# A change to a kernel

A Trainium2 kernel in Tile for eight cores. Each change is traced through the code before it is run; then its result is given, and at the end why.

## The inputs

From the reference program:

~~~python
kernel_name = 'mk_flamingo_gated_d1_seqx_r8_032073'
~~~

The reference program's inputs, by name, type and shape, before any split over the cores:

~~~text
x: bfloat16 [32, 64, 512]
ctx_4096: bfloat16 [32, 64, 512]
mask_BxSxS2_ff0: bfloat16 [32, 64, 64]
g_xattn: bfloat16 [1]
g_ffn: bfloat16 [1]
L0_xattn_wq: bfloat16 [512, 4096]
L0_xattn_wk: bfloat16 [512, 1024]
L0_xattn_wv: bfloat16 [512, 1024]
L0_xattn_wo: bfloat16 [4096, 512]
L0_ffn_route_w: bfloat16 [8, 512]
L0_ffn_A: bfloat16 [8, 16, 512]
L0_ffn_Bw: bfloat16 [8, 512, 16]
~~~

## The kernel

This version passes the check below.

~~~python
import math
import ml_dtypes
import numpy as np
import concourse.tile as tile
from concourse import mybir
from concourse.libnrt import (
    PhysicalAddress,
    get_dma_mask_from_physical,
    logical_to_physical_core_id,
)
BF = mybir.dt.bfloat16
F32 = mybir.dt.float32
ALU = mybir.AluOpType
ACTF = mybir.ActivationFunctionType
AX = mybir.AxisListType
SHARD = ("core_a", "core_b", "hbm")
EPS = 1e-5
NARM = 512
def input_shard_spec():
    return {
        "x": (SHARD, None, None),
        "ctx_4096": (SHARD, None, None),
        "mask_BxSxS2_ff0": (SHARD, None, None),
    }
def _tables():
    d, n = 128, 64
    inv = 1.0 / 10000.0 ** (np.arange(0, d, 2, dtype=np.float32) / d)
    ang = np.arange(n, dtype=np.float32)[None, :] * inv[:, None].astype(np.float32)
    cos = np.concatenate([np.cos(ang), np.cos(ang)], 0)
    sin = np.concatenate([np.sin(ang), np.sin(ang)], 0)
    sgn = np.concatenate([-np.ones((64, 1)), np.ones((64, 1))], 0)
    sc = 1.0 / math.sqrt(d)
    cols = [cos * sc, -sin * sgn * sc, cos, sin * sgn]
    return np.concatenate(cols, 1).astype(ml_dtypes.bfloat16)
def kernel(tc: tile.TileContext, ins: dict, outs: list) -> None:
    nc = tc.nc
    x, ctx, mask = ins["x"], ins["ctx_4096"], ins["mask_BxSxS2_ff0"]
    wq, wk, wv, wo = (ins["L0_xattn_" + n] for n in ("wq", "wk", "wv", "wo"))
    route, A, Bw = ins["L0_ffn_route_w"], ins["L0_ffn_A"], ins["L0_ffn_Bw"]
    out = outs[0]
    tab_d = nc.inline_tensor(_tables(), name="rope_tables")
    from contextlib import ExitStack
    with ExitStack() as es:
        const = es.enter_context(tc.tile_pool(name="const", bufs=1))
        wts = es.enter_context(tc.tile_pool(name="wts", bufs=1))
        work = es.enter_context(tc.tile_pool(name="work", bufs=3))
        es.enter_context(
            tc.manual_schedule(
                engines={
                    mybir.EngineType.PE,
                    mybir.EngineType.Activation,
                    mybir.EngineType.DVE,
                    mybir.EngineType.SP,
                }
            )
        )
        accp = es.enter_context(tc.psum_pool(name="accp", bufs=1))
        ps = es.enter_context(tc.psum_pool(name="ps", bufs=6))
        def bank(dt=F32):
            return ps.tile([128, 2048 // mybir.dt.size(dt)], dt, tag="w", name="w")
        zero = const.tile([128, 512], BF, name="zero")
        nc.vector.memset(zero[:], 0.0)
        ident_t = const.tile([128, 128], BF, name="ident")
        nc.gpsimd.memset(ident_t[:], 0.0)
        nc.gpsimd.affine_select(
            out=ident_t[:],
            in_=ident_t[:],
            compare_op=ALU.not_equal,
            fill=1.0,
            base=0,
            pattern=[[-1, 128]],
            channel_multiplier=1,
        )
        ident = ident_t[:]
        epst = const.tile([128, 1], F32, name="epst")
        nc.gpsimd.memset(epst[:], EPS)
        mhalf = const.tile([128, 1], F32, name="mhalf")
        nc.gpsimd.memset(mhalf[:], -0.5)
        ctx_t = [const.tile([128, 512], BF, name=f"ctx{t}") for t in range(2)]
        x_t = [const.tile([128, 512], BF, name=f"x{t}") for t in range(2)]
        cf = ctx[:, :, :].rearrange("b s d -> (b s) d")
        xf = x[:, :, :].rearrange("b s d -> (b s) d")
        wk_c = [wts.tile([128, 1024], BF, name=f"wk{c}") for c in range(4)]
        wv_c = [wts.tile([128, 1024], BF, name=f"wv{c}") for c in range(4)]
        wq_g = [wts.tile([128, 4, 512], BF, name=f"wq{g}") for g in range(8)]
        wo_g = [wts.tile([128, 4, 512], BF, name=f"wo{g}") for g in range(8)]
        tab = const.tile([128, 256], BF, name="tab")
        cq, sq, ck, sk = (tab[:, 64 * i : 64 + 64 * i] for i in range(4))
        gx = const.tile([128, 2], BF, name="gx")
        mk = const.tile([128, 4, 64], BF, name="mk")
        a_sb = const.tile([128, 512], BF, name="a_sb")
        r_sb = const.tile([8, 512], BF, name="r_sb")
        b_sb = const.tile([128, 4, 8, 16], BF, name="b_sb")
        nc.sync.dma_start(out=ctx_t[0][:], in_=cf[0:128, :])
        nc.scalar.dma_start(out=ctx_t[1][:], in_=cf[128:256, :])
        for c in range(4):
            nc.sync.dma_start(out=wk_c[c][:], in_=wk[c * 128 : (c + 1) * 128, :])
        nc.scalar.dma_start(out=tab[:], in_=tab_d[:, :])
        nc.scalar.dma_start(out=gx[:, 0:1], in_=ins["g_xattn"][None, :].to_broadcast([128, 1]))
        nc.scalar.dma_start(out=gx[:, 1:2], in_=ins["g_ffn"][None, :].to_broadcast([128, 1]))
        for t in range(2):
            nc.sync.dma_start(out=x_t[t][:], in_=xf[t * 128 : (t + 1) * 128, :])
        for c in range(4):
            nc.sync.dma_start(out=wv_c[c][:], in_=wv[c * 128 : (c + 1) * 128, :])
        wqv = wq[:, :].rearrange("(c p) n -> p c n", p=128)
        def load_wq(g, lo=0, hi=512):
            nc.sync.dma_start(
                out=wq_g[g][:, :, lo:hi], in_=wqv[:, :, g * 512 + lo : g * 512 + hi]
            )
        def load_wo(g):
            nc.sync.dma_start(
                out=wo_g[g][:],
                in_=wo[g * 512 : (g + 1) * 512, :].rearrange("(h p) n -> p h n", p=128),
            )
        load_wq(0, 0, 256)
        load_wq(0, 256, 512)
        load_wq(1)
        mr = mask[:, :, :].rearrange("b q k -> q b k")
        nc.sync.dma_start(out=mk[0:64], in_=mr)
        nc.sync.dma_start(out=mk[64:128], in_=mr)
        load_wq(2)
        load_wq(3)
        load_wq(4)
        load_wq(5)
        load_wq(6)
        load_wo(0)
        load_wq(7)
        for g in range(1, 6):
            load_wo(g)
        nc.sync.dma_start(out=a_sb[:], in_=A[:, :, :].rearrange("e r d -> (e r) d"))
        nc.sync.dma_start(out=r_sb[:], in_=route[:, :])
        for c in range(4):
            nc.sync.dma_start(
                out=b_sb[:, c],
                in_=Bw[:, c * 128 : (c + 1) * 128, :].rearrange("e o r -> o e r"),
            )
        load_wo(6)
        load_wo(7)
        tg = const.tile([128, 2], F32, name="tg")
        nc.scalar.activation(tg[:], gx[:], ACTF.Tanh)
        def warm(n):
            wps = bank()
            for _ in range(n):
                nc.tensor.matmul(wps[:], zero[:, 0:128], zero[:], start=True, stop=True)
        xn_pt = []
        def transpose_in(srcs, dst, copies=True):
            for t in range(2):
                pt = bank(BF)
                xn_pt.append(pt)
                for c in range(4):
                    nc.tensor.transpose(
                        pt[:, c * 128 : (c + 1) * 128], srcs[t][:, c * 128 : (c + 1) * 128], ident
                    )
                if copies:
                    copy_t(t, pt, dst)
        def copy_t(t, pt, dst):
            nc.vector.tensor_copy(
                dst[:, :, t * 128 : (t + 1) * 128],
                pt[:, 0:512].rearrange("p (c n) -> p c n", c=4),
            )
        warm(5)
        ctxT = const.tile([128, 4, 256], BF, name="ctxT")
        transpose_in(ctx_t, ctxT)
        warm(3)
        kps = [bank() for _ in range(4)]
        for c in range(4):
            for g in range(8):
                nc.tensor.matmul(
                    kps[g // 2][:, (g % 2) * 256 : (g % 2) * 256 + 256],
                    wk_c[c][:, g * 128 : (g + 1) * 128],
                    ctxT[:, c, :],
                    start=(c == 0 and g % 2 == 0),
                    stop=(c == 3 and g % 2 == 1),
                )
        def stats(src, mv):
            st = work.tile([128, 6], F32, name="st")
            nc.vector.bn_stats(st[:], src)
            nc.vector.bn_aggr(mv[:], st[:])
        xn = [work.tile([128, 512], BF, name=f"xn{t}") for t in range(2)]
        mvs = [work.tile([128, 2], F32, name=f"mv{t}") for t in range(2)]
        for t in range(2):
            stats(x_t[t][:], mvs[t])
        rs1 = [work.tile([128, 1], F32, name=f"rs{t}") for t in range(2)]
        for t in range(2):
            nc.gpsimd.tensor_scalar(rs1[t][:], mvs[t][:, 1:2], EPS, None, op0=ALU.add)
            nc.gpsimd.tensor_tensor(rs1[t][:], rs1[t][:], mhalf[:], op=ALU.pow)
        kr = const.tile([128, 8, 256], BF, name="kr")
        kw = const.tile([128, 8, 256], BF, name="kw")
        def k_rope(i):
            k0 = work.tile([128, 8, 64], BF, name="k0")
            k1 = work.tile([128, 8, 64], BF, name="k1")
            src = kps[i][:].rearrange("p (a s) -> p a s", s=64)
            nc.scalar.copy(k0[:], src)
            nc.scalar.copy(k1[0:64], src[64:128])
            nc.scalar.copy(k1[64:128], src[0:64])
            nc.vector.tensor_mul(k0[:], k0[:], ck.unsqueeze(1).to_broadcast([128, 8, 64]))
            nc.vector.tensor_mul(k1[:], k1[:], sk.unsqueeze(1).to_broadcast([128, 8, 64]))
            dst = kr[:, 2 * i : 2 * i + 2].rearrange("p g (b s) -> p (g b) s", s=64)
            nc.vector.tensor_add(dst, k0[:], k1[:])
            nc.gpsimd.tensor_copy(kw[0:64, 2 * i : 2 * i + 2], kr[64:128, 2 * i : 2 * i + 2])
            nc.gpsimd.tensor_copy(kw[64:128, 2 * i : 2 * i + 2], kr[0:64, 2 * i : 2 * i + 2])
        k_rope(0)
        for t in range(2):
            nc.vector.tensor_scalar(
                xn[t][:], x_t[t][:], mvs[t][:, 0:1], rs1[t][:], op0=ALU.subtract, op1=ALU.mult
            )
        k_rope(1)
        v_sb = const.tile([128, 2, 1024], BF, name="v_sb")
        vps = [
            [accp.tile([128, 512], F32, tag=f"acc{t}", name=f"acc{t}"), bank()] for t in range(2)
        ]
        for c in range(4):
            for t in range(2):
                for n in range(2):
                    nc.tensor.matmul(
                        vps[t][n][:],
                        ctxT[:, c, t * 128 : (t + 1) * 128],
                        wv_c[c][:, n * 512 : (n + 1) * 512],
                        start=(c == 0),
                        stop=(c == 3),
                    )
            if c == 2:
                xnT = const.tile([128, 4, 256], BF, name="xnT")
                transpose_in(xn, xnT, copies=False)
        for t in range(2):
            copy_t(t, xn_pt[2 + t], xnT)
        k_rope(2)
        k_rope(3)
        attnT = [wts.tile([128, 4, 256], BF, name=f"at{g}") for g in range(8)]
        qa, qb, s_ps, pe_g, pn_g, pT_g, pt_g = {}, {}, {}, {}, {}, {}, {}
        sm_g = {}
        def q_proj(g, j):
            pq = bank()
            for hh in range(2):
                h = 2 * j + hh
                for c in range(4):
                    nc.tensor.matmul(
                        pq[:, hh * 256 : hh * 256 + 256],
                        wq_g[g][:, c, h * 128 : (h + 1) * 128],
                        xnT[:, c, :],
                        start=(c == 0),
                        stop=(c == 3),
                    )
            if j == 0:
                qa[g] = work.tile([128, 4, 4, 64], BF, name="qa")
                qb[g] = work.tile([128, 4, 4, 64], BF, name="qb")
            q0 = work.tile([128, 4, 2, 64], BF, name="q0")
            nc.scalar.copy(
                q0[:].rearrange("p b h s -> p h b s"),
                pq[:].rearrange("p (h b s) -> p h b s", h=2, s=64),
            )
            for tt, dst in ((cq, qa), (sq, qb)):
                nc.vector.tensor_mul(
                    dst[g][:, :, 2 * j : 2 * j + 2, :],
                    q0[:],
                    tt.unsqueeze(1).unsqueeze(1).to_broadcast([128, 4, 2, 64]),
                )
        def scores(g):
            s = bank()
            for p in range(2):
                for b in range(4):
                    o = s[:, (p * 4 + b) * 64 : (p * 4 + b) * 64 + 64]
                    for i, (qq, kk) in enumerate(((qa, kr), (qb, kw))):
                        nc.tensor.matmul(
                            o,
                            qq[g][:, b, 2 * p : 2 * p + 2, :].rearrange("p h s -> p (h s)"),
                            kk[:, g, b * 64 : (b + 1) * 64],
                            start=(i == 0),
                            stop=(i == 1),
                        )
            sm = sm_g[g] = work.tile([128, 8, 64], F32, name="sm")
            mx = work.tile([128, 8], F32, name="mx")
            nc.vector.tensor_add(
                sm[:].rearrange("p (a b) k -> p a (b k)", a=2),
                s[:].rearrange("p (a n) -> p a n", a=2),
                mk[:].rearrange("p b k -> p (b k)").unsqueeze(1).to_broadcast([128, 2, 256]),
            )
            nc.vector.tensor_reduce(mx[:], sm[:], axis=AX.X, op=ALU.max)
            nc.vector.tensor_tensor(
                sm[:], sm[:], mx[:].unsqueeze(2).to_broadcast([128, 8, 64]), op=ALU.subtract
            )
        def expo(g):
            pe = pe_g[g] = work.tile([128, 8, 64], BF, name="pe")
            nc.scalar.activation(pe[:], sm_g[g][:], ACTF.Exp)
        def norm_p(g):
            pe = pe_g[g]
            su = work.tile([128, 8], F32, name="su")
            nc.vector.tensor_reduce(su[:], pe[:], axis=AX.X, op=ALU.add)
            nc.vector.reciprocal(su[:], su[:])
            pn_g[g] = work.tile([128, 8, 64], BF, name="pn")
            nc.gpsimd.tensor_tensor(
                pn_g[g][:], pe[:], su[:].unsqueeze(2).to_broadcast([128, 8, 64]), op=ALU.mult
            )
        def p_trans(g):
            pt = bank(BF)
            pnf = pn_g[g][:].rearrange("p a k -> p (a k)")
            for p in range(2):
                for bp in range(2):
                    nc.tensor.transpose(
                        pt[:, (bp * 2 + p) * 128 : (bp * 2 + p) * 128 + 128],
                        pnf[:, (p * 2 + bp) * 128 : (p * 2 + bp) * 128 + 128],
                        ident,
                    )
            pT = pT_g[g] = work.tile([128, 2, 256], BF, name="pT")
            nc.scalar.copy(pT[:].rearrange("p a n -> p (a n)"), pt[:, 0:512])
        def attend(g):
            av = [bank() for _ in range(2)]
            for bp in range(2):
                for e in range(2):
                    r = slice(e * 64, e * 64 + 64)
                    nc.tensor.matmul(
                        av[e][:, bp * 256 : bp * 256 + 256],
                        v_sb[r, bp, g * 128 : (g + 1) * 128],
                        pT_g[g][r, bp, :],
                        start=True,
                        stop=True,
                    )
            dst = attnT[g][:].rearrange("p h (bp e s) -> p e bp h s", bp=2, e=2)
            for e in range(2):
                nc.scalar.copy(
                    dst[:, e], av[e][:].rearrange("p (bp h s) -> p bp h s", bp=2, h=4)
                )
        acc = [None, None]
        def o_proj(g, t):
            if g == 0:
                acc[t] = accp.tile([128, 512], F32, tag=f"acc{t}", name=f"acc{t}")
                nc.tensor.matmul(acc[t][:], ident, x_t[t][:], start=True, stop=False)
            for h in range(4):
                nc.tensor.matmul(
                    acc[t][:],
                    attnT[g][:, h, t * 128 : (t + 1) * 128],
                    wo_g[g][:, h, :],
                    start=False,
                    stop=(g == 7 and h == 3),
                )
        def v_copy(t, n):
            nc.scalar.activation(
                v_sb[:, t, n * 512 : (n + 1) * 512], vps[t][n][:], ACTF.Copy, scale=tg[:, 0:1]
            )
        for i in range(8):
            q_proj(i, 0)
            if i == 0:
                v_copy(0, 0)
                v_copy(1, 0)
            if i >= 2:
                expo(i - 2)
                norm_p(i - 2)
            if i >= 3:
                p_trans(i - 3)
            q_proj(i, 1)
            if i == 0:
                v_copy(0, 1)
                v_copy(1, 1)
            if i >= 1:
                scores(i - 1)
            if i >= 3:
                attend(i - 3)
            if i >= 5:
                o_proj(i - 5, 0)
                o_proj(i - 5, 1)
        expo(6)
        norm_p(6)
        scores(7)
        p_trans(5)
        o_proj(3, 0)
        attend(5)
        expo(7)
        norm_p(7)
        p_trans(6)
        o_proj(4, 0)
        attend(6)
        arT = const.tile([128, 4, 136], BF, name="arT")
        for w_ in (a_sb, r_sb):
            n_ = w_.shape[0]
            ws = work.tile([128, 6], F32, name="st")
            wm = work.tile([128, 2], F32, name="mvw")
            nc.vector.bn_stats(ws[0:n_], w_[:])
            nc.vector.bn_aggr(wm[0:n_], ws[0:n_])
            nc.vector.tensor_scalar(w_[:], w_[:], wm[0:n_, 0:1], None, op0=ALU.subtract)
        pa = bank(BF)
        for c in range(4):
            nc.tensor.transpose(
                pa[:, c * 136 : c * 136 + 128], a_sb[:, c * 128 : (c + 1) * 128], ident
            )
            nc.tensor.transpose(
                pa[:, c * 136 + 128 : c * 136 + 136],
                r_sb[:, c * 128 : (c + 1) * 128],
                ident[0:8, 0:8],
            )
        nc.vector.tensor_copy(arT[:].rearrange("p c n -> p (c n)"), pa[:, 0:544])
        bT = const.tile([128, 512], BF, name="bT")
        pb = bank(BF)
        for c in range(4):
            nc.tensor.transpose(
                pb[:, c * 128 : (c + 1) * 128],
                b_sb[:, c].rearrange("p e r -> p (e r)"),
                ident,
            )
        nc.vector.tensor_scalar(bT[:], pb[:, 0:512], tg[:, 1:2], None, op0=ALU.mult)
        o_proj(5, 0)
        o_proj(6, 0)
        p_trans(7)
        o_proj(3, 1)
        attend(7)
        o_proj(4, 1)
        o_proj(7, 0)
        o_sb = [const.tile([128, 512], BF, name=f"o{t}") for t in range(2)]
        xb, x2, x2T, ph, mx, rv, wh, whT = ({} for _ in range(8))
        def ffn_copy(t):
            xb[t] = work.tile([128, 512], BF, name="xb")
            x2[t] = work.tile([128, 512], F32, name="x2")
            rv[t] = work.tile([128, 1], F32, name="rv")
            nc.scalar.copy(xb[t][:, 0:256], acc[t][:, 0:256])
            nc.vector.tensor_copy(xb[t][:, 256:512], acc[t][:, 256:512])
        def ffn_stats(t):
            mv = work.tile([128, 2], F32, name="mvf")
            stats(acc[t][:], mv)
            nc.vector.tensor_scalar(rv[t][:], mv[:, 1:2], EPS, None, op0=ALU.add)
            nc.vector.reciprocal(rv[t][:], rv[t][:])
            nc.scalar.copy(x2[t][:], acc[t][:])
        def ffn_trans(t):
            pt = bank(BF)
            for c in range(4):
                nc.tensor.transpose(
                    pt[:, c * 128 : (c + 1) * 128], xb[t][:, c * 128 : (c + 1) * 128], ident
                )
            x2T[t] = work.tile([128, 512], BF, name="x2T")
            nc.scalar.copy(x2T[t][:], pt[:, 0:512])
        def ffn_proj(t):
            ph[t] = bank()
            for c in range(4):
                nc.tensor.matmul(
                    ph[t][:, 0:136],
                    x2T[t][:, c * 128 : (c + 1) * 128],
                    arT[:, c, :],
                    start=(c == 0),
                    stop=(c == 3),
                )
        def ffn_select(t):
            mx[t] = work.tile([128, 1], F32, name="mxf")
            nc.vector.tensor_reduce(mx[t][:], ph[t][:, 128:136], axis=AX.X, op=ALU.max)
            wh[t] = work.tile([128, 8, 16], BF, name="wh")
            eq = work.tile([128, 8], F32, name="eq")
            nc.vector.tensor_scalar(eq[:], ph[t][:, 128:136], mx[t][:], None, op0=ALU.is_equal)
            nc.vector.tensor_tensor(
                wh[t][:],
                ph[t][:, 0:128].rearrange("p (e r) -> p e r", e=8),
                eq[:].unsqueeze(2).to_broadcast([128, 8, 16]),
                op=ALU.mult,
            )
            nc.vector.tensor_mul(rv[t][:], rv[t][:], mx[t][:])
        def ffn_whT(t):
            pw = bank(BF)
            nc.tensor.transpose(pw[:, 0:128], wh[t][:].rearrange("p e r -> p (e r)"), ident)
            whT[t] = work.tile([128, 128], BF, name="whT")
            nc.vector.tensor_copy(whT[t][:], pw[:, 0:128])
        def ffn_out(t):
            for n in range(2):
                pf = bank()
                cs = slice(n * 256, n * 256 + 256)
                nc.tensor.matmul(pf[:, 0:256], whT[t][:], bT[:, cs], start=True, stop=True)
                nc.vector.scalar_tensor_tensor(
                    o_sb[t][:, cs], pf[:, 0:256], rv[t][:], x2[t][:, cs], op0=ALU.mult, op1=ALU.add
                )
        ffn_copy(0)
        ffn_stats(0)
        o_proj(5, 1)
        ffn_trans(0)
        o_proj(6, 1)
        ffn_proj(0)
        ffn_select(0)
        o_proj(7, 1)
        ffn_copy(1)
        ffn_whT(0)
        ffn_stats(1)
        ffn_trans(1)
        ffn_out(0)
        ffn_proj(1)
        ffn_select(1)
        ffn_whT(1)
        ffn_out(1)
        every = const.tile([128, 2, 7, 512], BF, name="every")
        of = out[:, :, :].rearrange("b s d -> (b s) d").rearrange("(r t p) f -> t p r f", t=2, p=128)
        with tc.collective(
            replica_groups=[list(range(8))], shared_outs=[every[:]], sems=2
        ) as cc:
            for arm in tc.SwitchCoreId([mybir.EngineType.Pool, mybir.EngineType.SP], n=NARM):
                chip = arm.logical - arm.logical % 8
                rank = arm.logical % 8
                phys = [logical_to_physical_core_id(chip + r, arm.node_id_4) for r in range(8)]
                masks = [get_dma_mask_from_physical(phys[r], phys[0]) for r in range(8)]
                if rank:
                    for t in range(2):
                        cc.remote_dma(
                            every[:, t, rank - 1, :],
                            o_sb[t][:],
                            remote_sem=cc.sems[t],
                            pid=PhysicalAddress.from_phys(phys[0], node_id=arm.node_id_4).pnc,
                            routing_id=arm.pa.rid,
                            dma_engine_mask=masks[rank],
                        )
                else:
                    inc = sum(bin(m).count("1") for m in masks[1:])
                    cc.wait_entry_barrier(synchronizes=[every[:]])
                    for t in range(2):
                        nc.sync.dma_start(out=of[t, :, 0], in_=o_sb[t][:])
                        cc.wait_inc(cc.sems[t], inc, acquire=[every[:, t]])
                        nc.sync.dma_start(out=of[t, :, 1:8], in_=every[:, t])
~~~

## The check

Each version is built for the chip and then run in the instruction-level simulator with its race detector on. The run must end, and the outputs must be finite and agree with the reference within bounds. A version can fail by a data race, a semaphore race, a deadlock, NaN or inf, wrong values, a read of memory that it has not written, or a refusal by the build. The simulator fills memory that was never written with NaN and refuses most reads of bytes that still belong to an earlier tile. Tile gives a tile its slot at its first write; tiles of one tag take their slots in the order in which the code first writes them, while other ready work may be reordered; a deadlock over slots is found when the kernel is built.

## Change 1, to the kernel above

~~~diff
--- before.py
+++ after.py
@@ -228,7 +228,7 @@
         k_rope(3)
         attnT = [wts.tile([128, 4, 256], BF, name=f"at{g}") for g in range(8)]
         qa, qb, s_ps, pe_g, pn_g, pT_g, pt_g = {}, {}, {}, {}, {}, {}, {}
-        sm_g = {}
+        sm_g, mx_g, su_g = {}, {}, {}
         def q_proj(g, j):
             pq = bank()
             for hh in range(2):
@@ -269,28 +269,32 @@
                             stop=(i == 1),
                         )
             sm = sm_g[g] = work.tile([128, 8, 64], F32, name="sm")
-            mx = work.tile([128, 8], F32, name="mx")
+            mx = mx_g[g] = work.tile([128, 8], F32, name="mx")
             nc.vector.tensor_add(
                 sm[:].rearrange("p (a b) k -> p a (b k)", a=2),
                 s[:].rearrange("p (a n) -> p a n", a=2),
                 mk[:].rearrange("p b k -> p (b k)").unsqueeze(1).to_broadcast([128, 2, 256]),
             )
-            nc.vector.tensor_reduce(mx[:], sm[:], axis=AX.X, op=ALU.max)
-            nc.vector.tensor_tensor(
-                sm[:], sm[:], mx[:].unsqueeze(2).to_broadcast([128, 8, 64]), op=ALU.subtract
-            )
+            nc.vector.tensor_reduce(mx[:], sm[:], axis=AX.X, op=ALU.max, negate=True)
         def expo(g):
             pe = pe_g[g] = work.tile([128, 8, 64], BF, name="pe")
-            nc.scalar.activation(pe[:], sm_g[g][:], ACTF.Exp)
-        def norm_p(g):
-            pe = pe_g[g]
-            su = work.tile([128, 8], F32, name="su")
-            nc.vector.tensor_reduce(su[:], pe[:], axis=AX.X, op=ALU.add)
-            nc.vector.reciprocal(su[:], su[:])
+            su = su_g[g] = work.tile([128, 8], F32, name="su")
+            for j in range(8):
+                nc.scalar.activation(
+                    pe[:, j],
+                    sm_g[g][:, j],
+                    ACTF.Exp,
+                    bias=mx_g[g][:, j : j + 1],
+                    accum_out=su[:, j : j + 1],
+                )
+        def norm_p(g, eng):
             pn_g[g] = work.tile([128, 8, 64], BF, name="pn")
-            nc.gpsimd.tensor_tensor(
-                pn_g[g][:], pe[:], su[:].unsqueeze(2).to_broadcast([128, 8, 64]), op=ALU.mult
-            )
+            sb = su_g[g][:].unsqueeze(2).to_broadcast([128, 8, 64])
+            if eng is nc.vector:
+                nc.vector.reciprocal(su_g[g][:], su_g[g][:])
+                eng.tensor_tensor(pn_g[g][:], pe_g[g][:], sb, op=ALU.mult)
+            else:
+                eng.tensor_tensor(pn_g[g][:], pe_g[g][:], sb, op=ALU.divide)
         def p_trans(g):
             pt = bank(BF)
             pnf = pn_g[g][:].rearrange("p a k -> p (a k)")
@@ -303,7 +307,7 @@
                     )
             pT = pT_g[g] = work.tile([128, 2, 256], BF, name="pT")
             nc.scalar.copy(pT[:].rearrange("p a n -> p (a n)"), pt[:, 0:512])
-        def attend(g):
+        def attend(g, eng=None):
             av = [bank() for _ in range(2)]
             for bp in range(2):
                 for e in range(2):
@@ -317,22 +321,36 @@
                     )
             dst = attnT[g][:].rearrange("p h (bp e s) -> p e bp h s", bp=2, e=2)
             for e in range(2):
-                nc.scalar.copy(
-                    dst[:, e], av[e][:].rearrange("p (bp h s) -> p bp h s", bp=2, h=4)
-                )
-        acc = [None, None]
+                src = av[e][:].rearrange("p (bp h s) -> p bp h s", bp=2, h=4)
+                if e == 1 and eng is not None:
+                    eng.tensor_copy(dst[:, e], src)
+                else:
+                    nc.scalar.copy(dst[:, e], src)
+        TOK = ((0, 128), (128, 64), (192, 64))
+        acc = [None, None, None]
         def o_proj(g, t):
+            t0, n = TOK[t]
             if g == 0:
-                acc[t] = accp.tile([128, 512], F32, tag=f"acc{t}", name=f"acc{t}")
-                nc.tensor.matmul(acc[t][:], ident, x_t[t][:], start=True, stop=False)
+                acc[t] = (
+                    bank() if t == 2 else accp.tile([128, 512], F32, tag=f"acc{t}", name=f"acc{t}")
+                )
+                for c in range(4):
+                    nc.tensor.matmul(
+                        acc[t][:, c * n : (c + 1) * n],
+                        x_t[t0 // 128][:, c * 128 : (c + 1) * 128],
+                        ident[:, t0 % 128 : t0 % 128 + n],
+                        start=(c == 0),
+                        stop=False,
+                    )
             for h in range(4):
-                nc.tensor.matmul(
-                    acc[t][:],
-                    attnT[g][:, h, t * 128 : (t + 1) * 128],
-                    wo_g[g][:, h, :],
-                    start=False,
-                    stop=(g == 7 and h == 3),
-                )
+                for c in range(4):
+                    nc.tensor.matmul(
+                        acc[t][:, c * n : (c + 1) * n],
+                        wo_g[g][:, h, c * 128 : (c + 1) * 128],
+                        attnT[g][:, h, t0 : t0 + n],
+                        start=False,
+                        stop=(g == 7 and h == 3 and c == 3),
+                    )
         def v_copy(t, n):
             nc.scalar.activation(
                 v_sb[:, t, n * 512 : (n + 1) * 512], vps[t][n][:], ACTF.Copy, scale=tg[:, 0:1]
@@ -342,34 +360,32 @@
             if i == 0:
                 v_copy(0, 0)
                 v_copy(1, 0)
-            if i >= 2:
-                expo(i - 2)
-                norm_p(i - 2)
             if i >= 3:
-                p_trans(i - 3)
+                attend(i - 3)
+            if i >= 1:
+                scores(i - 1)
             q_proj(i, 1)
             if i == 0:
                 v_copy(0, 1)
                 v_copy(1, 1)
+            if i >= 2:
+                p_trans(i - 2)
             if i >= 1:
-                scores(i - 1)
-            if i >= 3:
-                attend(i - 3)
-            if i >= 5:
-                o_proj(i - 5, 0)
-                o_proj(i - 5, 1)
-        expo(6)
-        norm_p(6)
+                expo(i - 1)
+                norm_p(i - 1, nc.gpsimd)
+            if i >= 4:
+                o_proj(i - 4, 0)
+                o_proj(i - 4, 1)
+        attend(5)
         scores(7)
-        p_trans(5)
-        o_proj(3, 0)
-        attend(5)
-        expo(7)
-        norm_p(7)
         p_trans(6)
         o_proj(4, 0)
-        attend(6)
-        arT = const.tile([128, 4, 136], BF, name="arT")
+        expo(7)
+        norm_p(7, nc.vector)
+        attend(6, nc.vector)
+        o_proj(5, 0)
+        arT = const.tile([128, 4, 137], BF, name="arT")
+        nc.vector.memset(arT[:, :, 136:137], 1.0)
         for w_ in (a_sb, r_sb):
             n_ = w_.shape[0]
             ws = work.tile([128, 6], F32, name="st")
@@ -377,6 +393,10 @@
             nc.vector.bn_stats(ws[0:n_], w_[:])
             nc.vector.bn_aggr(wm[0:n_], ws[0:n_])
             nc.vector.tensor_scalar(w_[:], w_[:], wm[0:n_, 0:1], None, op0=ALU.subtract)
+        p_trans(7)
+        o_proj(4, 1)
+        o_proj(6, 0)
+        attend(7, nc.vector)
         pa = bank(BF)
         for c in range(4):
             nc.tensor.transpose(
@@ -387,7 +407,9 @@
                 r_sb[:, c * 128 : (c + 1) * 128],
                 ident[0:8, 0:8],
             )
-        nc.vector.tensor_copy(arT[:].rearrange("p c n -> p (c n)"), pa[:, 0:544])
+        nc.vector.tensor_copy(
+            arT[:, :, 0:136], pa[:, 0:544].rearrange("p (c n) -> p c n", c=4)
+        )
         bT = const.tile([128, 512], BF, name="bT")
         pb = bank(BF)
         for c in range(4):
@@ -397,92 +419,128 @@
                 ident,
             )
         nc.vector.tensor_scalar(bT[:], pb[:, 0:512], tg[:, 1:2], None, op0=ALU.mult)
-        o_proj(5, 0)
-        o_proj(6, 0)
-        p_trans(7)
-        o_proj(3, 1)
-        attend(7)
-        o_proj(4, 1)
+        o_proj(5, 1)
+        o_proj(6, 1)
         o_proj(7, 0)
-        o_sb = [const.tile([128, 512], BF, name=f"o{t}") for t in range(2)]
-        xb, x2, x2T, ph, mx, rv, wh, whT = ({} for _ in range(8))
-        def ffn_copy(t):
-            xb[t] = work.tile([128, 512], BF, name="xb")
-            x2[t] = work.tile([128, 512], F32, name="x2")
-            rv[t] = work.tile([128, 1], F32, name="rv")
-            nc.scalar.copy(xb[t][:, 0:256], acc[t][:, 0:256])
-            nc.vector.tensor_copy(xb[t][:, 256:512], acc[t][:, 256:512])
-        def ffn_stats(t):
-            mv = work.tile([128, 2], F32, name="mvf")
-            stats(acc[t][:], mv)
-            nc.vector.tensor_scalar(rv[t][:], mv[:, 1:2], EPS, None, op0=ALU.add)
-            nc.vector.reciprocal(rv[t][:], rv[t][:])
-            nc.scalar.copy(x2[t][:], acc[t][:])
-        def ffn_trans(t):
-            pt = bank(BF)
-            for c in range(4):
-                nc.tensor.transpose(
-                    pt[:, c * 128 : (c + 1) * 128], xb[t][:, c * 128 : (c + 1) * 128], ident
-                )
-            x2T[t] = work.tile([128, 512], BF, name="x2T")
-            nc.scalar.copy(x2T[t][:], pt[:, 0:512])
+        o_proj(7, 1)
+        o_sb = [const.tile([n, 512], BF, name=f"o{t}") for t, (_, n) in enumerate(TOK)]
+        xb, sq, x2, ph, hT, whT, rv = ({} for _ in range(7))
+        eqs = [const.tile([128, 8], BF, name=f"eq{t}") for t in range(3)]
+        for t in range(1, 3):
+            nc.gpsimd.memset(eqs[t][:], 0.0)
+        def ffn_in(t):
+            n = TOK[t][1]
+            xb[t] = work.tile([128, 4, n], BF, name=f"xb{t}")
+            sq[t] = work.tile([128, 4, n], BF, name=f"sq{t}")
+            src = acc[t][:, 0 : 4 * n].rearrange("p (c n) -> p c n", c=4)
+            nc.vector.tensor_copy(xb[t][:], src)
+            nc.scalar.activation(sq[t][:], src, ACTF.Square)
         def ffn_proj(t):
-            ph[t] = bank()
+            n = TOK[t][1]
+            pl = ph[t] = bank()
             for c in range(4):
                 nc.tensor.matmul(
-                    ph[t][:, 0:136],
-                    x2T[t][:, c * 128 : (c + 1) * 128],
-                    arT[:, c, :],
+                    pl[0:n, 0:9],
+                    xb[t][:, c],
+                    arT[:, c, 128:137],
                     start=(c == 0),
                     stop=(c == 3),
                 )
-        def ffn_select(t):
-            mx[t] = work.tile([128, 1], F32, name="mxf")
-            nc.vector.tensor_reduce(mx[t][:], ph[t][:, 128:136], axis=AX.X, op=ALU.max)
-            wh[t] = work.tile([128, 8, 16], BF, name="wh")
-            eq = work.tile([128, 8], F32, name="eq")
-            nc.vector.tensor_scalar(eq[:], ph[t][:, 128:136], mx[t][:], None, op0=ALU.is_equal)
-            nc.vector.tensor_tensor(
-                wh[t][:],
-                ph[t][:, 0:128].rearrange("p (e r) -> p e r", e=8),
-                eq[:].unsqueeze(2).to_broadcast([128, 8, 16]),
-                op=ALU.mult,
-            )
-            nc.vector.tensor_mul(rv[t][:], rv[t][:], mx[t][:])
-        def ffn_whT(t):
-            pw = bank(BF)
-            nc.tensor.transpose(pw[:, 0:128], wh[t][:].rearrange("p e r -> p (e r)"), ident)
-            whT[t] = work.tile([128, 128], BF, name="whT")
-            nc.vector.tensor_copy(whT[t][:], pw[:, 0:128])
+            ph_ = bank()
+            for c in range(4):
+                nc.tensor.matmul(
+                    ph_[:, 0:n], arT[:, c, 0:128], xb[t][:, c], start=(c == 0), stop=(c == 3)
+                )
+            pss = bank()
+            for c in range(4):
+                nc.tensor.matmul(
+                    pss[0:n, 0:1],
+                    sq[t][:, c],
+                    arT[:, c, 136:137],
+                    start=(c == 0),
+                    stop=(c == 3),
+                )
+            mx = work.tile([128, 1], F32, name="mxf")
+            nc.vector.tensor_reduce(mx[0:n], pl[0:n, 0:8], axis=AX.X, op=ALU.max)
+            nc.vector.tensor_scalar(eqs[t][0:n], pl[0:n, 0:8], mx[0:n], None, op0=ALU.is_equal)
+            hT[t] = work.tile([128, n], BF, name=f"hT{t}")
+            nc.scalar.copy(hT[t][:], ph_[:, 0:n])
+            m2 = work.tile([128, 1], F32, name="m2")
+            nc.scalar.activation(m2[0:n], pl[0:n, 8:9], ACTF.Square, scale=1.0 / 512)
+            r = rv[t] = work.tile([128, 1], F32, name=f"rv{t}")
+            return n, mx, m2, pss, r
+        def ffn_var(t, args):
+            n, mx, m2, pss, r = args
+            nc.vector.scalar_tensor_tensor(
+                r[0:n], pss[0:n, 0:1], 1.0 / 512, m2[0:n], op0=ALU.mult, op1=ALU.subtract
+            )
+            nc.vector.tensor_scalar(r[0:n], r[0:n], 0.0, EPS, op0=ALU.max, op1=ALU.add)
+            nc.vector.reciprocal(r[0:n], r[0:n])
+            nc.vector.tensor_mul(r[0:n], r[0:n], mx[0:n])
+        def ffn_sel(t):
+            n = TOK[t][1]
+            pq = bank()
+            nc.tensor.matmul(
+                pq[:, 0:n],
+                eqs[t][:].unsqueeze(2).to_broadcast([128, 8, 16]),
+                ident[:, 0:n],
+                start=True,
+                stop=True,
+            )
+            px = bank()
+            for c in range(4):
+                nc.tensor.matmul(
+                    px[0:n, c * 128 : (c + 1) * 128],
+                    xb[t][:, c],
+                    ident,
+                    start=(c == 0),
+                    stop=(c == 3),
+                )
+            whT[t] = work.tile([128, n], BF, name=f"whT{t}")
+            nc.vector.tensor_mul(whT[t][:], hT[t][:], pq[:, 0:n])
+            x2[t] = work.tile([128, 512], BF, name=f"x2{t}")
+            nc.scalar.copy(x2[t][0:n], px[0:n, :])
         def ffn_out(t):
-            for n in range(2):
+            n = TOK[t][1]
+            for hf in range(2):
                 pf = bank()
-                cs = slice(n * 256, n * 256 + 256)
-                nc.tensor.matmul(pf[:, 0:256], whT[t][:], bT[:, cs], start=True, stop=True)
+                cs = slice(hf * 256, hf * 256 + 256)
+                nc.tensor.matmul(pf[0:n, 0:256], whT[t][:], bT[:, cs], start=True, stop=True)
                 nc.vector.scalar_tensor_tensor(
-                    o_sb[t][:, cs], pf[:, 0:256], rv[t][:], x2[t][:, cs], op0=ALU.mult, op1=ALU.add
-                )
-        ffn_copy(0)
-        ffn_stats(0)
-        o_proj(5, 1)
-        ffn_trans(0)
-        o_proj(6, 1)
-        ffn_proj(0)
-        ffn_select(0)
-        o_proj(7, 1)
-        ffn_copy(1)
-        ffn_whT(0)
-        ffn_stats(1)
-        ffn_trans(1)
+                    o_sb[t][:, cs],
+                    pf[0:n, 0:256],
+                    rv[t][0:n],
+                    x2[t][0:n, cs],
+                    op0=ALU.mult,
+                    op1=ALU.add,
+                )
+        ffn_in(0)
+        ffn_in(1)
+        o_proj(0, 2)
+        o_proj(1, 2)
+        a0 = ffn_proj(0)
+        o_proj(2, 2)
+        a1 = ffn_proj(1)
+        ffn_sel(0)
+        ffn_var(0, a0)
+        o_proj(3, 2)
+        o_proj(4, 2)
+        ffn_sel(1)
         ffn_out(0)
-        ffn_proj(1)
-        ffn_select(1)
-        ffn_whT(1)
+        ffn_var(1, a1)
+        o_proj(5, 2)
+        o_proj(6, 2)
         ffn_out(1)
-        every = const.tile([128, 2, 7, 512], BF, name="every")
-        of = out[:, :, :].rearrange("b s d -> (b s) d").rearrange("(r t p) f -> t p r f", t=2, p=128)
+        o_proj(7, 2)
+        ffn_in(2)
+        a2 = ffn_proj(2)
+        ffn_sel(2)
+        ffn_var(2, a2)
+        ffn_out(2)
+        every = [const.tile([n, 7, 512], BF, name=f"every{t}") for t, (_, n) in enumerate(TOK)]
+        of = out[:, :, :].rearrange("b s d -> (b s) d").rearrange("(r n) f -> n r f", n=256)
         with tc.collective(
-            replica_groups=[list(range(8))], shared_outs=[every[:]], sems=2
+            replica_groups=[list(range(8))], shared_outs=[e[:] for e in every], sems=3
         ) as cc:
             for arm in tc.SwitchCoreId([mybir.EngineType.Pool, mybir.EngineType.SP], n=NARM):
                 chip = arm.logical - arm.logical % 8
@@ -490,9 +548,9 @@
                 phys = [logical_to_physical_core_id(chip + r, arm.node_id_4) for r in range(8)]
                 masks = [get_dma_mask_from_physical(phys[r], phys[0]) for r in range(8)]
                 if rank:
-                    for t in range(2):
+                    for t in range(3):
                         cc.remote_dma(
-                            every[:, t, rank - 1, :],
+                            every[t][:, rank - 1, :],
                             o_sb[t][:],
                             remote_sem=cc.sems[t],
                             pid=PhysicalAddress.from_phys(phys[0], node_id=arm.node_id_4).pnc,
@@ -501,8 +559,9 @@
                         )
                 else:
                     inc = sum(bin(m).count("1") for m in masks[1:])
-                    cc.wait_entry_barrier(synchronizes=[every[:]])
-                    for t in range(2):
-                        nc.sync.dma_start(out=of[t, :, 0], in_=o_sb[t][:])
-                        cc.wait_inc(cc.sems[t], inc, acquire=[every[:, t]])
-                        nc.sync.dma_start(out=of[t, :, 1:8], in_=every[:, t])
+                    cc.wait_entry_barrier(synchronizes=[e[:] for e in every])
+                    for t, (t0, n) in enumerate(TOK):
+                        nc.sync.dma_start(out=of[t0 : t0 + n, 0], in_=o_sb[t][:])
+                    for t, (t0, n) in enumerate(TOK):
+                        cc.wait_inc(cc.sems[t], inc, acquire=[every[t][:]])
+                        nc.sync.dma_start(out=of[t0 : t0 + n, 1:8], in_=every[t][:])
~~~

### Trace

1. The hunks, in order.
 - `mx_g, su_g` dicts are added.
 - `scores` makes a negated maximum and drops the subtract.
 - `expo` becomes eight activations with `bias` and `accum_out`.
 - `norm_p` takes an engine: divide on gpsimd, reciprocal and multiply on vector.
 - `attend` may copy its second half on vector.
 - `o_proj` is transposed and split into three token groups `TOK`. The third group takes a `bank()` of tag "w".
 - The main loop and tail are reordered.
 - `arT` grows to 137 columns with a ones column.
 - The FFN is rewritten with new work tags `xb0..2, sq0..2, hT0..2, m2, rv0..2, whT0..2, x20..2` and const tags `eq0..2, o0..2`.
 - `every` becomes three tiles with three semaphores, and the output DMAs change.

2. Softmax. `sm` holds the masked score and `mx` its negated maximum. `bias=mx_g[g][:, j : j + 1]` gives exp(s - max). `su` is fp32 and takes one column per j, and all eight are written before `norm_p` reads them. Dividing by the sum equals the old reciprocal and multiply. No gpsimd operand is in PSUM.

3. Does the new order read anything before it is made?
 - i=1: `scores(0)` follows both `q_proj(0, j)`, then `expo(0)` and `norm_p(0)`.
 - i=2: `p_trans(0)`. i=3: `attend(0)`. i=4: `o_proj(0, 0)`.
 - i=7: `attend(4)`, `scores(6)`, `p_trans(5)`, `norm_p(6)`, `o_proj(3, ·)`.
 - Tail: `attend(5)`, `scores(7)`, `p_trans(6)`, `norm_p(7)`, `attend(6)`, `o_proj(5, 0)`, `p_trans(7)`, `attend(7)`, with `o_proj(7, ·)` last.

 Each t gets g = 0..7 once, in order, and each producer comes first.

4. Transposed `o_proj`. The seed is `x_t[t0 // 128]` chunk c against `ident[:, t0 % 128 : ...]`. For t=2 that is x_t[1] with columns 64:128, giving tokens 192..255. Only c=0 has `start`. As the Trainium skill states on PSUM, that clears the bits of the whole bank over the written quadrants, so c=1..3 overwrite and later matmuls add. For t=1, columns 0:256 are written and `src = acc[t][:, 0 : 4 * n]` reads exactly those.

5. Can the six "w" slots deadlock with `acc[2]` held from `o_proj(0, 2)` to `ffn_in(2)`?
 - Slots come from a free pool. acc2, pl0, ph0, pss0, pl1 and ph1 fill six.
 - pss1 then needs pl0 or ph0, whose readers (maximum, is_equal, hT copy, m2) are all issued inside `ffn_proj(0)`.
 - pq0 takes the other. px0 waits for pl1 or ph1, both read inside `ffn_proj(1)`, ahead of `ffn_sel(0)` on DVE and ACT.
 - pss0 is released by `ffn_var(0)`, pss1 by `ffn_var(1)`.

 The chain moves.

6. FFN arithmetic. `pl[0:n, 0:9]` holds eight logits and the sum. `pss` is the sum of squares. `r` = pss/512 - mean², clamped, plus EPS, inverted, times the maximum: the old rv. `pq[er, tok]` repeats eq over the 16 ranks. Rows 64..127 of `eqs[1]` and `eqs[2]` are zeroed by `nc.gpsimd.memset(eqs[t][:], 0.0)`, so the full-height matmul reads no unwritten bytes. `x2` goes through bf16, one extra rounding. The stationary operand is a broadcast `[128, 8, 16]` left unflattened; whether the builder's shape check accepts it is not among the printed lines.

7. `sq` is rebound from the rope table to a dict. `q_proj` reads `sq`, but its last call, `q_proj(7, 1)`, has run by then. DVE and ACT both read `acc[t]` in `ffn_in`; the framework serializes same-bank accesses by two engines.

8. Output. `of` maps row r*256+n to `[n, r]`, so `of[t0 : t0 + n, 1:8]` matches `every[t]` of shape `[n, 7, 512]`. Each semaphore is met by one group of seven senders, and `wait_inc` acquires that tile.

9. SBUF space grows, with three slots per work tag. Is it enough? Bytes per partition, rounded to 32:
 - wts: wk 8192, wv 8192, wq 32768, wo 32768, attnT 16384 = 98304.
 - const before `every`: zero 1024, ident 256, epst and mhalf 64, ctx and x 4096, tab 512, gx 32, mk 512, a/r/b 3072, tg 32, ctxT 2048, kr/kw/v_sb 12288, xnT 2048, arT 1120, bT 1024, o 3072, eq 96 = 31296.
 - `every`: three tiles of 7*512*2 = 7168 = 21504. A 64-partition tile still reserves its bytes on all 128. const = 52800.
 - work, one slot each: st 32, mv 64, xn 2048, rs 64, k0/k1 2048, qa/qb 4096, q0 1024, sm 2048, mx 32, pe 1024, su 32, pn 1024, pT 1024, mvw 32 = 14592. New: xb 2048, sq 2048, mxf 32, hT 512, m2 32, rv 96, whT 512, x2 3072 = 8352. Sum 22944, times 3 = 68832.

 Total 98304 + 52800 + 68832 = 219936.

10. The limit. The Trainium skill's SBUF page gives 224 KiB active less 16 KiB of descriptor scratch, about 208 KiB usable. The total is about 7,000 over. The old version by the same count: const 44480, work 19328 * 3 = 57984, total 200768, which fits. Could pools overlap in time? All three enter the one `ExitStack` and live to the end. Could a tag written once take one slot? The rule is that a tag has `bufs` slots, and work has `bufs=3`; a builder that reserves fewer for single-use tags (`xb0`, `x20`, ...) would fit, but no printed line shows that.

11. Weighing. Dataflow, slots, semaphores and values close. The one place that does not is space: single-use FFN tags in a pool of three slots plus a third 7168-byte receive tile take the sum past the usable bytes. That would be met at build, before any run. The forecast is a build refusal for lack of SBUF, with real doubt over how single-use tags are reserved.

Verdict before the run: the build refuses it (chance of passing: 42 in 100).

### Result

The version was refused by the build.

~~~text
AssertionError: tensor_tensor on nc.gpsimd: divide with in0 dt.bfloat16, in1 dt.float32 and out dt.bfloat16 has no Pool-engine datapath: with a floating-point out the Pool engine runs only pow, or add, subtract and mult on floating-point inputs (neuron-cc: NCC_IBIR766 "the Pool engine only supports pow/add/subtract/mult for float TensorTensor", or NCC_IXCG966 / NCC_IXCG083 when in0 is a 32- or 64-bit integer); use nc.vector.tensor_tensor
~~~

## Trying a fix

The message names a `tensor_tensor` on `nc.gpsimd` with op divide, in0 bfloat16, in1 float32 and out bfloat16. That is the `else` branch that the change put into `norm_p`: `pe_g[g]` and `pn_g[g]` are `BF`, and `sb` broadcasts the `F32` tile `su_g[g]`. With a floating-point out, Pool runs only pow, add, subtract and mult. The first caller is `norm_p(i - 1, nc.gpsimd)` at i = 1; only `norm_p(7, nc.vector)` takes the other branch. Step 2 checked the algebra and PSUM, not the operation. To keep the large multiply on Pool, the repair must supply the inverse sum before it. Running `nc.vector.reciprocal` for both engines does so and leaves the large multiply on Pool; moving the whole division to Vector would give up that placement. No other printed line divides on Pool.

~~~diff
--- before.py
+++ after.py
@@ -291,9 +291,6 @@
             pn_g[g] = work.tile([128, 8, 64], BF, name="pn")
             sb = su_g[g][:].unsqueeze(2).to_broadcast([128, 8, 64])
-            if eng is nc.vector:
-                nc.vector.reciprocal(su_g[g][:], su_g[g][:])
-                eng.tensor_tensor(pn_g[g][:], pe_g[g][:], sb, op=ALU.mult)
-            else:
-                eng.tensor_tensor(pn_g[g][:], pe_g[g][:], sb, op=ALU.divide)
+            nc.vector.reciprocal(su_g[g][:], su_g[g][:])
+            eng.tensor_tensor(pn_g[g][:], pe_g[g][:], sb, op=ALU.mult)
         def p_trans(g):
             pt = bank(BF)
~~~

Both callers now use a Vector reciprocal and a multiply, the pair that the passing kernel used with the same dtypes. The reciprocal waits for `expo(g)`, which needs only earlier Vector work, so no cycle forms. The refusal came while the code was being traced, so later faults may still be hidden: step 9 counts 219936 bytes against about 208 KiB, and the broadcast stationary operand in `ffn_sel` is untried. Space is the main doubt. Chance of passing: 50 in 100.

The patched version was refused by the build.

~~~text
AssertionError: matmul: the stationary operand (lhsT) lowers to [[8, 128], [1, 8], [0, 16]], which must be a [K, M] pattern with exactly one free dimension (got 3 dims including the partition dim); slice or rearrange lhsT so its free dims merge (the compiler back end: "RHS AP can only have one free dimension")
~~~

### A second try, on top of the first

The first fault is gone; the build now reaches `ffn_sel`, where a fault that it hid shows. The message's `[[8, 128], [1, 8], [0, 16]]` is `eqs[t][:].unsqueeze(2).to_broadcast([128, 8, 16])`: row 8 over 128 partitions, eight experts of step 1, sixteen repeats of step 0. Steps 1 and 0 cannot merge, while a stationary operand may have one free dimension. Step 6 left this open. The repair must supply 128 stored values per partition: `is_equal` writes the repeats into `[128, 8, 16]` tiles, which flatten. Zeroing still covers rows 64..127. Three such tiles add 672 bytes to step 9's 219936, above its about 208 KiB, so `xb`, `sq` and `x2`, each name written once, also move from `work` to `wts`, which has `bufs=1`.

~~~diff
--- before.py
+++ after.py
@@ -423,11 +423,11 @@
         o_sb = [const.tile([n, 512], BF, name=f"o{t}") for t, (_, n) in enumerate(TOK)]
         xb, sq, x2, ph, hT, whT, rv = ({} for _ in range(7))
-        eqs = [const.tile([128, 8], BF, name=f"eq{t}") for t in range(3)]
+        eqs = [const.tile([128, 8, 16], BF, name=f"eq{t}") for t in range(3)]
         for t in range(1, 3):
             nc.gpsimd.memset(eqs[t][:], 0.0)
         def ffn_in(t):
             n = TOK[t][1]
-            xb[t] = work.tile([128, 4, n], BF, name=f"xb{t}")
-            sq[t] = work.tile([128, 4, n], BF, name=f"sq{t}")
+            xb[t] = wts.tile([128, 4, n], BF, name=f"xb{t}")
+            sq[t] = wts.tile([128, 4, n], BF, name=f"sq{t}")
             src = acc[t][:, 0 : 4 * n].rearrange("p (c n) -> p c n", c=4)
             nc.vector.tensor_copy(xb[t][:], src)
@@ -460,5 +460,11 @@
             mx = work.tile([128, 1], F32, name="mxf")
             nc.vector.tensor_reduce(mx[0:n], pl[0:n, 0:8], axis=AX.X, op=ALU.max)
-            nc.vector.tensor_scalar(eqs[t][0:n], pl[0:n, 0:8], mx[0:n], None, op0=ALU.is_equal)
+            nc.vector.tensor_scalar(
+                eqs[t][0:n],
+                pl[0:n, 0:8].unsqueeze(2).to_broadcast([n, 8, 16]),
+                mx[0:n],
+                None,
+                op0=ALU.is_equal,
+            )
             hT[t] = work.tile([128, n], BF, name=f"hT{t}")
             nc.scalar.copy(hT[t][:], ph_[:, 0:n])
@@ -480,5 +486,5 @@
             nc.tensor.matmul(
                 pq[:, 0:n],
-                eqs[t][:].unsqueeze(2).to_broadcast([128, 8, 16]),
+                eqs[t][:].rearrange("p e r -> p (e r)"),
                 ident[:, 0:n],
                 start=True,
@@ -496,5 +502,5 @@
             whT[t] = work.tile([128, n], BF, name=f"whT{t}")
             nc.vector.tensor_mul(whT[t][:], hT[t][:], pq[:, 0:n])
-            x2[t] = work.tile([128, 512], BF, name=f"x2{t}")
+            x2[t] = wts.tile([128, 512], BF, name=f"x2{t}")
             nc.scalar.copy(x2[t][0:n], px[0:n, :])
         def ffn_out(t):
~~~

The flattened tile lowers to one free dimension of 128, and the broadcast moves to a Vector input read, where a step of 0 already occurs. Moving the three single-use groups saves 2 * 7168 = 14336 bytes, so the count becomes 219936 + 672 - 14336 = 206272, below about 208 KiB. No name loses a slot that it needs. What remains untried is the later build, the run of the transposed FFN and the three-semaphore output. Chance of passing: 72 in 100.

The patched version passed the check.

The pass shows both refusals cured; the patched version was not run on a chip. The reciprocals for g = 0..6 return to Vector, so part of the Pool placement is given up. The move to `wts` was not tested alone, so a lack of space is not proven. "above its about 208 KiB": that limit is step 10's. "needs only earlier Vector work" leaves out the slots: from g = 3 on, `expo(g)` also waits for Pool's multiply of g - 3, the last reader of the `pe` slot; that multiply comes earlier too, so no cycle forms. "must supply 128 stored values" holds only while the repeated selection stays stationary.

## Why change 1 failed

Two rules decide, both from the build's messages. With a floating-point output, Pool's `tensor_tensor` runs pow, or add, subtract and mult on floating-point inputs, and nothing else. A matmul's stationary operand needs exactly one free dimension after lowering. Before the change `norm_p` gave Pool only the mult, and the selection's broadcast was an input of a Vector `tensor_tensor`, not of a matmul.

On a chip. The build refuses this version, so no program exists and nothing reaches a chip.

The trace in hindsight. The forecast of a refusal was right, but by a wrong cause: the trace predicted lack of SBUF. Step 2 closed its case with "Dividing by the sum equals the old reciprocal and multiply. No gpsimd operand is in PSUM." That checks values and memory, not whether Pool has the operation. Step 6 left the unflattened operand open, and the second refusal settled it against the change.

Steps 9 and 10 recount to 219936 bytes, about 7,000 above the usable space of about 208 KiB, but neither message speaks of space. The patched version moved `xb`, `sq` and `x2` before that total was tested, so the doubt about single-use tags stays open. Step 11's "The one place that does not is space" is false: the divide and the stationary operand did not close either.

To carry over. When a change gives a gpsimd `tensor_tensor` a new `op` or new dtypes, check the operation with its dtypes against what Pool runs: for a floating-point output the message allows pow, or add, subtract and mult on floating-point inputs, not divide. When it makes a view with several free dimensions, broadcast or not, a stationary operand, check that they merge into one.
